# A change to a kernel

A Trainium2 kernel in raw Bass. Each change is traced through the code before it is run; then its result is given, and at the end why.

## The inputs

From the reference program:

~~~python
kernel_name = 'mk_gnn_resnorm_d4_gnn_r32_f2e241'
~~~

The reference program's inputs, by name, type and shape:

~~~text
x: float32 [3125, 128]
src: int32 [100000]
dst: int32 [100000]
L0_gnn_W: float32 [128, 128]
L0_gnn_b: float32 [128]
L0_gnn_a: float32 []
L1_gnn_W1_l: float32 [128, 128]
L1_gnn_b1: float32 [128]
L1_gnn_W1_r: float32 [128, 128]
L1_gnn_W2_l: float32 [128, 128]
L1_gnn_b2: float32 [128]
L1_gnn_W2_r: float32 [128, 128]
L2_gnn_weight: float32 [4, 128, 128]
L2_gnn_w_ih: float32 [384, 128]
L2_gnn_w_hh: float32 [384, 128]
L2_gnn_b_ih: float32 [384]
L2_gnn_b_hh: float32 [384]
L3_gnn_ctx: float32 [1, 64]
L3_gnn_W1: float32 [128, 128]
L3_gnn_b1: float32 [128]
L3_gnn_W2: float32 [128, 128]
L3_gnn_b2: float32 [128]
L3_gnn_Wg: float32 [64, 128]
L3_gnn_bg: float32 [128]
L3_gnn_Wb: float32 [64, 128]
~~~

## The kernel

This version passes the check below. Parts that the changes do not touch are left out, as marked.

~~~python
from contextlib import ExitStack
import concourse.bass as bass
from concourse import mybir
F32 = mybir.dt.float32
F16 = mybir.dt.float16
I32 = mybir.dt.int32
ALU = mybir.AluOpType
ACT = mybir.ActivationFunctionType
AX = mybir.AxisListType
D = 128
P = 125
N = 3125
NC = N // P
E = 100000
EC = E // P
W = 5
NWIN = N // W
WT, WP = 5, 125
WC = NC * W
SB, RB, GB = 8, 4, 4
SR = SB * RB
GS = SR * GB
EP, EJ = 100, 8
QW = 8
NQ = -(-NWIN // QW)
RING = 3
PLACE = 128
TW = SR + RB
MAXSLOT = NWIN * (EC + 1)
MAXROUND = MAXSLOT // SR + 1
HALF = 0.5
ROUND = 12582912.0
BLOCKS = (4, 4, 4, 4, 3, 3, 3)
START = [sum(BLOCKS[:b]) for b in range(len(BLOCKS))]
NB, CPB = len(BLOCKS), max(BLOCKS)
assert sum(BLOCKS) == NC and WT * WP == NWIN and NWIN % QW == 1 and GS == 128 and WC == P
SCALE = 4096.0
ROWB = 11.5
EPS = 1e-5
def chunks_of(b):
    return BLOCKS[b]
def build(nc, x_d, dst_d, edges_d, w0_d, b0_d, a_d, w1lt_d, b1_d, w1rt_d, w2lt_d, b2_d, w2rt_d,
          wpack_d, whht_d, gbias_d, bc_d, ctx_d, w31_d, b31_d, w32_d, rowin_d, wgb_d, out_d):
    wc_s = nc.dram_tensor("gate_weights", [4, D, 3 * D], F32, kind="Internal").ap()
    rows_s = nc.dram_tensor("gate_rows", [2, D], F32, kind="Internal").ap()
    x2_s = nc.dram_tensor("x2", [N, D], F32, kind="Internal").ap()
    keys_s = nc.dram_tensor("edge_keys", [EC + 2, 2 * P], F32, kind="Internal").ap()
    with ExitStack() as ctx:
        def sem(name):
            return ctx.enter_context(nc.semaphore(name))
        counts = ctx.enter_context(nc.sbuf_tensor("counts", [128, NC * N + 1], F16))
        ATX = counts[0:P + 1, 0:NC * N].rearrange("p (c d) -> p c d", c=NC)
        AT = ATX[0:P]
        before_counts = counts.bitcast(F32)
        def pre(off, count, parts=128):
            return before_counts[0:parts, off:off + count]
        ARENA = 56576
        arena = ctx.enter_context(nc.sbuf_tensor("arena", [128, ARENA // 4], F32))
        def at(off, count, dt=F32, parts=128):
            size = 2 if dt == F16 else 4
            assert off % 4 == 0 and off + count * size <= ARENA, (off, count)
            words = -(-count * size // 4)
            v = arena[0:parts, off // 4:off // 4 + words]
            return (v if dt == F32 else v.bitcast(dt))[:, 0:count]
        O_XT, O_PA, O_PB, O_AG = 0, 12512, 31712, 44512
        O_XS, O_U, O_W = 46528, 48576, 50624
        O_ID, O_SM = 54208, 54720
        XT = at(O_XT, N)
        PA = [at(O_PA + 6400 * k, NC * D, F16, P).rearrange("p (c f) -> p c f", f=D) for k in range(2)]
        PB = [at(O_PB + 6400 * k, NC * D, F16, P).rearrange("p (c f) -> p c f", f=D) for k in range(2)]
        AG = at(O_AG, CPB * P)
        XS = at(O_XS, CPB * P)
        RX = at(O_XS, CPB * D, F32, P).rearrange("p (c f) -> p c f", f=D)
        U2 = [at(o, CPB * D, F32, P).rearrange("p (c f) -> p c f", f=D) for o in (O_U, O_PA + 12800)]
        U3 = [*U2, RX]
        XALL = at(O_PB, NC * D, F32, P).rearrange("p (c f) -> p c f", f=D)
        WA = at(O_W, D)
        WB = at(O_W + 512, D)
        BB = at(O_W + 1024, D, F32, P)
        T = at(O_W + 1536, CPB * D, F32, P).rearrange("p (c f) -> p c f", f=D)
        WCG = at(O_W, 3 * D)
        WHH = at(O_W + 1536, 3 * D)
        O_P3 = O_PA + 12800
        GR = at(O_XS, CPB * P)
        GZ = at(O_U, CPB * P)
        NX = at(O_P3 + 2048, CPB * P)
        X3 = at(O_P3, CPB * D, F32, P).rearrange("p (c f) -> p c f", f=D)
        X2 = at(O_P3 + 4096, CPB * D, F32, P).rearrange("p (c f) -> p c f", f=D)
        ident = at(O_ID, D)
# ... lines 90 to 99 left out
        gb = small["gb"]
        sq, mx, sc, si, bd, bc = (small[k] for k in ("sq", "mx", "sc", "si", "bd", "bc"))
        ones = at(o, 2, F16, P)
        IH = at(o + 4, P, F16, P)
        EPSC = at(o + 256, 1, F32, P)
        FORE = START[NB - 1]
        DEGR = [at(O_AG, FORE * P, F16, NC), at(28000, (NC - FORE) * P, F16, NC)]
        LM = at(0, RB * 2 * SB * 128, F16, P).rearrange("p (r tj n k) -> p r tj n k", r=RB, tj=SB, k=2)
        IO2 = at(16384, 2 * P, F16, P).rearrange("p (n k) -> p n k", k=2)
        IOW = at(16896, 640, F16)
        CMP = at(18176, WT * GS, F16, WP).rearrange("p (t s) -> p t s", t=WT)
        EB = at(20456, 2 * P)
        two = EB.rearrange("p (e h) -> p e h", h=2)
        KN = at(22956, P)
        KR = at(23956, 2 * 2 * GS, F16, P)
        TABW = at(24992, 4 * GB * TW, I32, 1)
        ENDR = at(27296, NQ, I32, 1)
        DLT = at(27612, WT * 4, F16, WP).rearrange("p (t k) -> p t k", k=4)
        ADW = at(27652, 6, F16, WP)
        QDW = at(27664, 6, F16, WP)
        WK = at(27676, 1)
        CK = at(27680, 1)
        IDX = at(27684, 1, I32)
        SBASE = at(27692, 1)
        ZR = at(27696, 1)
        NRD = at(27700, 4, I32, 1)
        PRE = at(27716, WT, F32, WP)
        PCOL = at(27736, 1)
        ZZ = at(27740, 128, F16)
        WCT = pre(0, 12 * D)
        WGB = pre(1536, 2 * D, 64)
        WPK = pre(1792, 10 * D)
        GWT, WIHT = WPK[:, 0:4 * D], WPK[:, 4 * D:7 * D]
        di = pre(3072, EJ * P, EP).bitcast(I32)
        ROWS = pre(4072, WT * P, WP).bitcast(I32).rearrange("p (t e) -> p t e", t=WT)
        FW = pre(4700, EJ * NWIN // 2, EP).bitcast(F16).rearrange("p (j w) -> p j w", j=EJ)
        GW = pre(7200, EJ * NWIN // 2, EP).bitcast(F16).rearrange("p (j w) -> p j w", j=EJ)
        ONEF = pre(9700, WP, WP)
        TRI = pre(9825, WP, WP)
        STEP = pre(9950, WP, WP)
        CORNER = pre(10075, WP, WP)
        SHIFT = pre(10200, WP, WP)
        NEXT = pre(10325, WP, WP)
        MASK = pre(10450, 2 * EP, EP)
        DIAG = pre(10650, 2 * EP, EP)
        MSC = pre(10850, 2 * EP, EP)
        FROM = pre(11050, 64, WP).bitcast(F16)[:, 0:P]
        UPTO = pre(11114, 64, WP).bitcast(F16)[:, 0:P]
        HIT = pre(11178, 128, WP).bitcast(F16)[:, 0:2 * P].rearrange("p (h e) -> p h e", h=2)
        row = pre(11306, 4 * D, 1)
        ctxc = pre(11818, 1, 64)
        SQT = pre(11820, D)
        O16 = pre(11948, 64).bitcast(F16)
        PMA, PMB, SMA, SMB = (pre(12012 + 12 * i, 12, EP) for i in range(4))
        BASE = pre(12060, 2, EP)
        PM = pre(12062, EJ, EP)
        SM = pre(12070, EJ, EP)
        IWF = pre(12078, WT, WP)
        TB = pre(12083, WT, WP)
        FIX = pre(12088, WT, WP).bitcast(I32)
        FF = pre(12093, WT, WP)
        GF = pre(12098, WT + 1, WP)
        FL = pre(12104, 2 * WT, WP).rearrange("p (t h) -> p t h", h=2)
        XB = pre(12114, WT, WP)
        XG = pre(12119, WT, WP)
        CNT = pre(12124, WT, WP)
        V3 = pre(12129, 2 * WT, WP).rearrange("p (k t) -> p k t", k=2)
        XABS = pre(12160, NC * D, P)
        MI = pre(12144, WT, WP).bitcast(I32)
        EDG = pre(15400, 2 * EJ * P, EP).bitcast(I32).rearrange("p (e h) -> p e h", h=2)
        EKEY = pre(17400, 2 * EJ * P, EP).rearrange("p (e h) -> p e h", h=2)
        ECH = pre(19400, EJ * P, EP)
        NOKEY = pre(20400, 4 * P, 1)
        win = ctx.enter_context(nc.psum_tensor("windows", [128, 6 * 512], F32))
        places = win.bitcast(mybir.dt.uint8)
        ps = [win[:, 512 * i:512 * (i + 1)] for i in range(6)]
        ps += [ctx.enter_context(nc.psum_tensor(f"bank{i}", [128, 512], F32)) for i in range(6, 8)]
        names = (
# ... lines 178 to 182 left out
            "rounds_ready ends_ready "
# ... lines 184 to 191 left out
        S = {n: sem(n) for n in names}
        block = ctx.enter_context(nc.Block())
        STAGES = [("prep", None, PA), ("gcn0", PA, PB), ("sage1", PB, PA), ("sage2", PA, PB),
                  ("gru", PB, PA), ("gru", PA, PB), ("gru", PB, PA),
                  ("gru_last", PA, PB), ("gcn1", PB, PA), ("gcn2", PA, None)]
        NS = len(STAGES)
        gru_no = {4: 0, 5: 1, 6: 2, 7: 3}
        def cols(b):
            return P * START[b], P * chunks_of(b)
        plan = {}
        total = {}
        def event(name, key, inc=1):
            total[name] = total.get(name, 0) + inc
            plan[(name,) + key] = total[name]
# ... lines 206 to 244 left out
        def val(name, s, b=None):
            return plan[(name, s) if b is None else (name, s, b)]
        def before(name, s, b):
            keys = [(name, t, c) for t in range(s + 1) for c in range(NB) if (t, c) < (s, b)]
            for k in reversed(keys):
                if k in plan:
                    return plan[k]
            return None
        @block.sync
        def _(sp):
            sp.dma_start(di, dst_d.rearrange("(p f) -> p f", p=EP)).then_inc(S["edges_in"], 16)
            sp.dma_start(EDG.rearrange("p e h -> p (e h)"),
                         edges_d[0:EC, :].rearrange("(p j) i -> p (j i)", p=EP)).then_inc(S["pairs_in"], 16)
            sp.dma_start(WPK, wpack_d).then_inc(S["wpack_in"], 16)
            sp.dma_start(WGB, wgb_d).then_inc(S["vectors_in"], 16)
            sp.dma_start(ctxc, ctx_d).then_inc(S["vectors_in"], 16)
            sp.dma_start(row[:, 0:2 * D], rowin_d).then_inc(S["vectors_in"], 16)
            sp.dma_start(gb, gbias_d).then_inc(S["vectors_in"], 16)
            sp.dma_start(bc, bc_d).then_inc(S["vectors_in"], 16)
            sp.dma_start(ab, a_d.rearrange("(a b) -> a b", a=1).to_broadcast([P, 1])).then_inc(S["vectors_in"], 16)
            sp.dma_start(XALL, x_d.rearrange("(c p) f -> p c f", p=P)).then_inc(S["x_in"], 16)
            sp.wait_ge(S["nokey_ready"], 1)
            sp.dma_start(keys_s[EC:EC + 2, :].rearrange("(a j) i -> a (j i)", a=1), NOKEY).then_inc(S["ekey_stored"], 16)
            sp.wait_ge(S["ekey_ready"], 1)
            sp.dma_start(keys_s[0:EC, :].rearrange("(p j) i -> p (j i)", p=EP),
                         EKEY.rearrange("p e h -> p (e h)")).then_inc(S["ekey_stored"], 16)
            sp.wait_ge(S["wc_done"], 4)
            sp.dma_start(wc_s.rearrange("l p i -> p l i"),
                         WCT.rearrange("p (l i) -> p l i", l=4)).then_inc(S["wc_kept"], 16)
            sp.wait_ge(S["rows_done"], 1)
            sp.dma_start(rows_s, row[:, 2 * D:4 * D]).then_inc(S["rows_kept"], 16)
            sp.wait_ge(S["rows_kept"], 16)
            sp.wait_ge(S["wc_kept"], 16)
# ... lines 278 to 335 left out
        CONST_ALL = 17
        @block.gpsimd
        def _(pool):
            def const(ins):
                ins.then_inc(S["consts"], 1)
                count[0] += 1
# ... lines 342 to 354 left out
            assert count[0] == CONST_ALL
            pool.iota(MI, [[WP, WT]], base=0, channel_multiplier=1).then_inc(S["library"], 1)
            chunks = dst_d.rearrange("(c e) -> c e", e=P)
            pool.wait_ge(S["rows_asked"], 1)
# ... lines 359 to 362 left out
            def gather():
                pool.indirect_dma_start(EB, None, keys_s,
                                        bass.IndirectOffsetOnAxis(ap=IDX, axis=1)).then_inc(S["gather_in"], 16)
# ... lines 366 to 369 left out
            pool.partition_all_reduce(sq, sq, 128, bass.bass_isa.ReduceOp.add).then_inc(S["sums_done"], 1)
            pool.wait_ge(S["max_ready"], 1)
            pool.partition_all_reduce(mx, mx, 128, bass.bass_isa.ReduceOp.max).then_inc(S["max_done"], 1)
            pool.wait_ge(S["rounds_ready"], 1)
            groups = pool.value_load(NRD[0:1, 1:2], min_val=EC // GS, max_val=MAXROUND // GB)
            with pool.Fori(0, groups) as g:
# ... lines 376 to 380 left out
        def _(dve):
            n = [0]
            made = {}
            def step(ins, name=None):
                if name is None:
                    n[0] += 1
                    ins.then_inc(S["dve_step"], 1)
                    dve.wait_ge(S["dve_step"], n[0])
                else:
                    made[name] = made.get(name, 0) + 1
                    ins.then_inc(S[name], 1)
                    dve.wait_ge(S[name], made[name])
# ... lines 393 to 434 left out
            dve.wait_ge(S["chunks_ready"], 1)
            dve.scalar_tensor_tensor(EKEY[:, :, 1], ECH, -float(P), EDG[:, :, 1], ALU.mult, ALU.add)
            dve.scalar_tensor_tensor(EKEY[:, :, 0], EDG[:, :, 0], float(NC), ECH, ALU.mult, ALU.add).then_inc(S["ekey_ready"], 1)
            dve.wait_ge(S["first_mm"], 1)
            dve.tensor_scalar(FIX, ps[5][0:WP, 0:WT], float(EC - 1), None, ALU.min).then_inc(S["rows_asked"], 1)
            step(dve.tensor_scalar(FF, ps[5][0:WP, 0:WT], float(EC - 1), None, ALU.min))
            dve.wait_ge(S["diag_mm"], 2)
# ... lines 442 to 449 left out
            ioe = IOW[0:WP, 0:WP]
# ... lines 451 to 453 left out
            step(dve.tensor_scalar(STEP, ioe, PCOL[0:WP], 1.0, ALU.subtract, ALU.is_equal))
            dve.wait_ge(S["consts"], CONST_ALL)
            dve.tensor_tensor(STEP, ident[0:WP, 0:WP], STEP, ALU.subtract)
# ... lines 457 to 459 left out
            dve.tensor_scalar(TRI, ioe, PCOL[0:WP], None, ALU.is_gt)
            dve.wait_ge(S["wpack_in"], 16)
# ... lines 462 to 478 left out
            dve.tensor_scalar(V3[:, 0, :], FL[:, :, 0], -2.0, 2.0 * P, ALU.mult, ALU.add)
# ... lines 480 to 482 left out
            step(dve.tensor_scalar(CNT, CNT, 1.0, None, ALU.max), "cnt_ready")
            step(dve.tensor_scalar(XG, IWF, 1.0 / (QW * RING), -0.5 + 0.5 / (QW * RING), ALU.mult, ALU.add))
            step(dve.tensor_scalar(XG, XG, ROUND, ROUND, ALU.add, ALU.subtract))
            step(dve.scalar_tensor_tensor(XG, XG, float(QW * RING), IWF, ALU.mult, ALU.is_equal))
            step(dve.tensor_scalar(ADW[:, 0:WT], XG, -4.0 * PLACE * QW * RING, 4.0 * PLACE, ALU.mult, ALU.add))
            dve.memset(ADW[0:1, 0:1], 0.0)
            dve.wait_ge(S["library"], 1)
            step(dve.tensor_scalar(MI, MI, QW - 1, None, ALU.bitwise_and))
            step(dve.tensor_scalar(QDW[:, 0:WT], MI, 0.0, None, ALU.is_equal))
            dve.wait_ge(S["cnt_mm"], 1)
            step(dve.tensor_copy(PRE, ps[4][0:WP, 0:WT]))
            step(dve.tensor_tensor(V3[:, 1, :], FF, PRE, ALU.subtract), "first_ready")
            def windows_of(g):
                if not isinstance(g, int) or g > 0:
                    dve.wait_ge(S["tables_mm"], g)
                for t in range(WT):
                    i = dve.tensor_scalar(CMP[:, t, :], IOW[0:WP, 0:GS], PRE[:, t:t + 1], None, ALU.is_ge)
                i.then_inc(S["cmp_done"], 1)
            def rows_of(g):
                dve.wait_ge(S["tables_mm"], g + 1)
                if not isinstance(g, int) or g > 0:
                    dve.wait_ge(S["wk_ready"], g)
                dve.tensor_scalar(CK, ps[6][:, 2:3], SBASE, float(EC), ALU.add, ALU.min).then_inc(S["ck_ready"], 1)
                dve.tensor_scalar(WK, ps[6][:, 0:1], float(NC), None, ALU.mult).then_inc(S["wk_ready"], 1)
                dve.wait_ge(S["ck_ready"], g + 1)
                dve.scalar_tensor_tensor(IDX, CK, 2.0 * P, ps[6][:, 1:2], ALU.mult, ALU.add).then_inc(S["idx_ready"], 1)
                dve.tensor_copy(TABW[:, bass.ds((g & 3) * (GB * TW), GB * TW)],
                                ps[6][0:1, 8:8 + GB * TW]).then_inc(S["tables_read"], 1)
                dve.wait_ge(S["tables_read"], g + 1)
                dve.tensor_scalar(SBASE, SBASE, float(GS), None, ALU.add)
                dve.tensor_scalar(PRE, PRE, -float(GS), None, ALU.add)
            def keys_of(g):
                dve.wait_ge(S["gather_in"], 16 * (g + 1))
                dve.wait_ge(S["wk_ready"], g + 1)
                if not isinstance(g, int) or g > 0:
                    dve.wait_ge(S["kr_mm"], g)
                dve.tensor_scalar(KN, two[:, :, 0], WK, None, ALU.subtract).then_inc(S["keys_made"], 1)
            def turned_of(g):
                dve.wait_ge(S["kr_mm"], g + 1)
                dve.tensor_scalar(KR[:, bass.ds((g & 1) * (2 * GS), 2 * GS)].rearrange(
                                      "p (b t s) -> p t b s", t=2, s=SB),
                                  ps[7][0:P, 0:2 * GS].rearrange("p (t b s) -> p t b s", t=2, s=SB),
                                  2000.0, -2000.0, ALU.min, ALU.max).then_inc(S["kr_kept"], 1)
            windows_of(0)
            step(dve.memset(SBASE, 0.0))
            step(dve.tensor_copy(SBASE, PCOL))
            dve.wait_ge(S["delta_mm"], 1)
            step(dve.tensor_copy(DLT[:, :, 1:3], ps[5][0:WP, 0:2 * WT].rearrange("p (k t) -> p t k", k=2)), "delta_ready")
            step(dve.tensor_scalar(NRD[:, 2:3], ps[4][0:1, WT:WT + 1], -1.0, None, ALU.add))
            dve.tensor_scalar(NRD[:, 1:2], NRD[:, 2:3], 7, None, ALU.logical_shift_right)
            step(dve.tensor_scalar(NRD[:, 3:4], NRD[:, 2:3], 5, None, ALU.logical_shift_right))
            step(dve.tensor_scalar(NRD[:, 0:1], NRD[:, 3:4], 1.0, None, ALU.add), "rounds_ready")
            dve.tensor_scalar(ENDR[:, 0:NQ - 1], ps[5][0:1, 17:16 + NQ], float(SR), None, ALU.add)
            step(dve.tensor_scalar(ENDR[:, NQ - 1:NQ], NRD[:, 0:1], float(SR), float(SR), ALU.mult, ALU.add),
                 "ends_ready")
            dve.tensor_copy(IO2, IOW[0:P, 0:P].rearrange("p (n k) -> p n k", k=1).broadcast_to([P, P, 2]))
            rows_of(0)
            dve.wait_ge(S["rows_mm"], 1)
            dve.tensor_tensor(row[:, 2 * D:3 * D], ps[3][0:1, 0:D], row[:, 0:D], ALU.add).then_inc(S["gate_pre"], 1)
            dve.wait_ge(S["vectors_in"], 16 * 6)
            dve.tensor_tensor(gb[:, 0:2], gb[:, 0:2], gb[:, 3:5], ALU.add)
            dve.scalar_tensor_tensor(mx[:, 0:2], bc, -1.0, bc, ALU.mult, ALU.max)
            step(dve.memset(mx[:, 2:3], 0.0))
            dve.wait_ge(S["x_abs"], 1)
            step(dve.tensor_reduce(mx[0:P, 2:3], XABS, AX.X, ALU.max), "max_ready")
# ... lines 548 to 551 left out
            def hot(turn, first=0, last=RB):
                for r in range(first, last):
                    dve.wait_ge(S["slots_done"], turn * SR + (r + 1) * SB)
                    key = KR[:, bass.ds((turn & (2 * GB - 1)) * (2 * SR) + r * 2 * SB, 2 * SB)]
                    dve.tensor_tensor(LM[:, r, :, 0:P, :],
                                      IO2.rearrange("p (a n) k -> p a n k", a=1).broadcast_to([P, SB, P, 2]),
                                      key.rearrange("p (j a k) -> p j a k", a=1, k=2).broadcast_to([P, SB, P, 2]),
                                      ALU.is_equal).then_inc(S["hot_ready"], 1)
            keys_of(0)
            turned_of(0)
            rounds = dve.value_load(NRD[0:1, 0:1], min_val=EC // SR, max_val=MAXROUND)
            groups = dve.value_load(NRD[0:1, 1:2], min_val=EC // GS, max_val=MAXROUND // GB)
            with dve.Fori(0, groups) as g:
# ... lines 565 to 570 left out
                hot(g * GB + 3, 0, RB // 2)
                keys_of(g + 1)
                hot(g * GB + 3, RB // 2)
                turned_of(g + 1)
            with dve.Fori(0, dve.snap(rounds - groups * GB, min_val=1, max_val=GB)) as i:
                dve.wait_ge(S["kr_kept"], groups + 1)
                hot(groups * GB + i)
            dve.wait_ge(S["max_done"], 1)
# ... lines 579 to 593 left out
            def wait(name, v):
                if v:
                    dve.wait_ge(S[name], v)
# ... lines 597 to 610 left out
            step(dve.memset(EPSC, EPS))
            dve.wait_ge(S["win_kept"], -(-FORE * P // (QW * W)))
            for b in range(NB - 1):
                loops(1, b)
            def degrees(h):
                cs = (slice(0, FORE), slice(FORE, NC))[h]
                dve.wait_ge(S["deg_mm"], h + 1)
                deg = ps[7 - h][0:P, cs]
                dve.tensor_scalar(sd[:, cs], deg, 1.0, None, ALU.add).then_inc(S["deg_plus"], 1)
                step(dve.tensor_scalar(s1[:, cs], deg, 1.0, None, ALU.max))
                dve.reciprocal(s1[:, cs], s1[:, cs])
                dve.wait_ge(S["deg_root"], h + 1)
                step(dve.reciprocal(dinv[:, cs], sd[:, cs]))
                step(dve.tensor_scalar(dsc[:, cs], dinv[:, cs], sc[0:P, 0:1], None, ALU.mult), "dsc_ready")
            def lower(b):
                wait("upper_done", b + 1)
                for c in range(START[b], START[b] + chunks_of(b)):
                    i = dve.scalar_tensor_tensor(PA[1][:, c, :], XALL[:, c, :], dsc[:, c:c + 1], PA[0][:, c, :],
                                                 ALU.mult, ALU.subtract)
                i.then_inc(S["parts_done"], 1)
# ... lines 631 to 639 left out
            def each(m, fn, name=None):
                for j in range(m):
                    ins = fn(j)
                step(ins, name)
            def norm(s, b, v, m, name=None):
                each(m, lambda j: dve.bn_stats(st[:, j, :], v[:, j, :]))
                each(m, lambda j: dve.bn_aggr(mv[:, j, :], st[:, j, :]), "var_ready")
                wait("sd_ready", val("sd_ready", s, b))
                step(dve.reciprocal(rs[:, 0:m], rs[:, 0:m]))
                each(m, lambda j: dve.tensor_scalar(v[:, j, :], v[:, j, :], mv[:, j, 0:1], rs[:, j:j + 1],
                                                    ALU.subtract, ALU.mult), name)
            def split2(v, cs, out, scale=SCALE):
                step(dve.tensor_scalar(out[0][:, cs, :], v, scale, None, ALU.mult))
                step(dve.scalar_tensor_tensor(out[1][:, cs, :], v, scale, out[0][:, cs, :], ALU.mult,
                                              ALU.subtract), "parts_done")
# ... lines 655 to 663 left out
                def own(v, j):
                    return v[:, c0 + j:c0 + j + 1]
# ... lines 666 to 731 left out
            def rest(s, b):
                m, c0 = chunks_of(b), START[b]
                cs = slice(c0, c0 + m)
                u, t = U3[b % 3][:, 0:m, :], T[:, 0:m, :]
                if b >= 3:
                    wait(f"out_stored{b % 3}", val(f"out_stored{b % 3}", s, b - 3))
                step(dve.tensor_tensor(t, PB[0][:, cs, :], PB[1][:, cs, :], ALU.add))
                each(m, lambda j: dve.scalar_tensor_tensor(u[:, j, :], t[:, j, :], sd[:, c0 + j:c0 + j + 1], BB,
                                                           ALU.mult, ALU.add))
# ... lines 741 to 757 left out
        def _(pe):
            pe.wait_ge(S["consts"], 2)
            pe.wait_ge(S["iota_ready"], 1)
            pe.matmul(ps[4][:, 0:1], IOW[0:1, 0:128], O16[0:1, 0:1], start=True, stop=True).then_inc(S["col_mm"], 1)
            pe.wait_ge(S["diag_ready"], 1)
            pe.matmul(ps[4][0:EP, 0:EP], ONEF[0:EP, 0:EP], DIAG[:, 0:EP], start=True, stop=True).then_inc(S["diag_mm"], 1)
            def count_hits(to, what, ready, done):
                pe.matmul(to[0:WP, 0:WT], ZZ[:, 0:WP], ZZ[:, 0:WT], start=True, stop=False, skip_group_check=True)
                for j in range(EJ):
                    pe.wait_ge(S[ready], j + 1)
                    for t in range(WT):
                        i = pe.matmul(to[0:WP, t:t + 1], what[:, j, t * WP:(t + 1) * WP], O16[0:EP, 0:1],
                                      start=False, stop=j == EJ - 1, skip_group_check=True)
                i.then_inc(S[done], 1)
# ... lines 772 to 781 left out
            pe.wait_ge(S["ends_known"], 1)
            pe.matmul(ps[6][0:WP, 0:WT], SHIFT, GF[:, 0:WT], start=True, stop=False)
            pe.matmul(ps[6][0:WP, 0:WT], NEXT, GF[:, 1:WT + 1], start=False, stop=True).then_inc(S["shift_mm"], 1)
            pe.matmul(ps[4][0:WP, 0:WT + 1], ZZ[:, 0:WP], ZZ[:, 0:WT + 1], start=True, stop=False, skip_group_check=True)
            pe.wait_ge(S["cnt_ready"], 1)
            for t in range(1, WT):
                pe.matmul(ps[4][0:WP, t:WT], ONEF, CNT[:, 0:WT - t], start=False, stop=False, skip_group_check=True)
            pe.matmul(ps[4][0:WP, 0:WT], TRI, CNT, start=False, stop=True, skip_group_check=True)
            for t in range(WT):
                i = pe.matmul(ps[4][0:WP, WT:WT + 1], ONEF, CNT[:, t:t + 1], start=False, stop=t == WT - 1,
                              skip_group_check=True)
            i.then_inc(S["cnt_mm"], 1)
            pe.wait_ge(S["first_ready"], 1)
            pe.matmul(ps[5][0:WP, 0:2 * WT], ZZ[:, 0:WP], ZZ[:, 0:2 * WT], start=True, stop=False, skip_group_check=True)
            for k in range(2):
                pe.matmul(ps[5][0:WP, k * WT + 1:(k + 1) * WT], CORNER, V3[:, k, 0:WT - 1], start=False, stop=False,
                          skip_group_check=True)
            pe.matmul(ps[5][0:WP, 0:2 * WT], STEP, V3.rearrange("p k t -> p (k t)"), start=False, stop=True,
                      skip_group_check=True)
            o_ = 16
            for t in range(WT):
                f = -t * WP % QW
                m = len(range(f, WP, QW))
                i = pe.matmul(ps[5][0:1, o_:o_ + m], PRE[:, t:t + 1], ident[0:WP, f:WP:QW], start=False,
                              stop=True, skip_group_check=True)
                o_ += m
            i.then_inc(S["delta_mm"], 1)
            def tables(g):
                pe.wait_ge(S["cmp_done"], g + 1)
                if not isinstance(g, int) or g > 0:
                    pe.wait_ge(S["tables_read"], g)
                for t in range(WT):
                    pe.matmul(ps[6][:, 0:3], CMP[:, t, :], DLT[:, t, 0:3], start=t == 0, stop=t == WT - 1,
                              skip_group_check=True)
                rows = ps[6][0:1, 8:8 + GB * TW].rearrange("p (r s) -> p r s", s=TW)
                for t in range(WT):
                    pe.matmul(rows[:, :, RB:TW], ADW[:, t:t + 1], CMP[:, t, :].rearrange("p (r s) -> p r s", s=SR),
                              start=t == 0, stop=t == WT - 1, skip_group_check=True)
                for t in range(WT):
                    i = pe.matmul(rows[:, :, 0:RB], QDW[:, t:t + 1],
                                  CMP[:, t, SB - 1:GS:SB].rearrange("p (r s) -> p r s", s=RB),
                                  start=t == 0, stop=t == WT - 1, skip_group_check=True)
                i.then_inc(S["tables_mm"], 1)
            def turn_keys(g):
                pe.wait_ge(S["keys_made"], g + 1)
                if not isinstance(g, int) or g > 0:
                    pe.wait_ge(S["kr_kept"], g)
                pe.transpose(ps[7][0:P, 0:GS], two[:, :, 1], ident)
                i = pe.transpose(ps[7][0:P, GS:2 * GS], KN, ident)
                i.then_inc(S["kr_mm"], 1)
            pe.wait_ge(S["delta_ready"], 1)
            tables(0)
            pe.wait_ge(S["vectors_in"], 16 * 6)
            pe.wait_ge(S["wc_done"], 4)
            pe.matmul(ps[3][0:1, 0:D], ctxc, WGB[:, 0:D], start=True, stop=True)
            pe.matmul(ps[3][0:1, D:2 * D], ctxc, WGB[:, D:2 * D], start=True, stop=True).then_inc(S["rows_mm"], 1)
            pe.wait_ge(S["rows_done"], 1)
            pe.wait_ge(S["ends_ready"], 1)
            for q in range(2 * RING):
                i = pe.matmul(ps[q][:, 0:4 * 128].rearrange("p (a b) -> p a b", a=4), ZZ,
                              ZZ.rearrange("p (a b) -> p a b", a=1).broadcast_to([128, 4, 128]),
                              start=True, stop=False, skip_group_check=True)
            i.then_inc(S["zeroed"], RING)
            pe.sem_inc(S["slots_done"], SR)
            turn_keys(0)
            rounds_made = [0]
            def add_up(turn, turned=None):
                table = [pe.alloc_register(f"pe_table{rounds_made[0]}_{j}") for j in range(TW)]
                pairs = [pe.alloc_register(f"pe_pairs{rounds_made[0]}_{j}") for j in range(RB)]
                rounds_made[0] += 1
                pe.load(table[0:TW - SB], TABW[0:1, bass.ds((turn & (4 * GB - 1)) * TW, TW - SB)])
                for r in range(RB):
                    if r == RB // 2 and turned is not None:
                        turn_keys(turned)
                    if r == RB - 1:
                        pe.load(table[TW - SB:TW], TABW[0:1, bass.ds((turn & (4 * GB - 1)) * TW + TW - SB, SB)])
                    to = [places[:, bass.ds(pe.snap(table[RB + r * SB + i], donate=True, min_val=0,
                                                    max_val=4 * PLACE * (QW * RING - 1), guaranteed_mod_val=0,
                                                    out_of_modulus=4), 4 * WC)].bitcast(F32) for i in range(SB)]
                    for ap in to:
                        pe.lower_ap(ap)
                    pe.reg_alu(pairs[r], table[r], 1, ALU.max)
                    begun = pe.snap(pairs[r], min_val=1, max_val=NQ)
                    pe.wait_ge(S["hot_ready"], turn * RB + r + 1)
                    pe.wait_ge(S["zeroed"], begun)
                    for i in range(SB):
                        pe.matmul(to[i], LM[:, r, i // 2, :, i % 2], LM[:, r, SB // 2 + i // 2, 0:WC, i % 2],
                                  start=False, stop=False, skip_group_check=True).then_inc(S["slots_done"], 1)
            rounds = pe.value_load(NRD[0:1, 0:1], min_val=EC // SR, max_val=MAXROUND)
            groups = pe.value_load(NRD[0:1, 1:2], min_val=EC // GS, max_val=MAXROUND // GB)
            with pe.Fori(0, groups) as g:
# ... lines 873 to 877 left out
                add_up(g * GB + 3, g + 1)
            with pe.Fori(0, pe.snap(rounds - groups * GB, min_val=1, max_val=GB)) as i:
                pe.wait_ge(S["tables_read"], groups + 1)
                add_up(groups * GB + i)
            for h, (f, l) in enumerate(((0, FORE), (FORE, NC))):
# ... lines 883 to 887 left out
            def wait(name, v):
                if v:
                    pe.wait_ge(S[name], v)
            def spmm(s, b, first=0, last=NC):
                pin = STAGES[s][1]
                o_, m = cols(b)
# ... lines 894 to 939 left out
            def turn_new(s, b):
                if STAGES[s][0].startswith("gru"):
                    wait("nx_ready", val("nx_ready", s, b))
                    prev = (s, b - 1) if b else (s - 1, NB - 1)
                    if STAGES[prev[0]][0] == "gru":
                        wait("parts_done", val("parts_done", *prev))
                    elif b:
                        wait("tn_free", val("tn_free", *prev))
                    for j in range(chunks_of(b)):
                        i = pe.transpose(ps[6][0:P, j * D:(j + 1) * D], NX[:, j * P:(j + 1) * P], ident)
                    i.then_inc(S["tn_done"], 1)
            def turn_rows(s, b):
                if ("tf_done", s, b) in plan:
                    wait("u_ready", val("u_ready", s, b))
                    wait("xt_ready", before("xt_ready", s, b))
                    v = X3 if STAGES[s][0] == "gru_last" else U2[b % 2]
                    for j in range(chunks_of(b)):
                        i = pe.transpose(ps[7][:, j * P:(j + 1) * P], v[:, j, :], ident[0:P, 0:P])
                    i.then_inc(S["tf_done"], 1)
# ... lines 959 to 1010 left out
            def eight(half):
                return win[:, 1024 * half:1024 * (half + 1)].rearrange("p (m x) -> p m x", m=QW)[:, :, 0:WC]
            def keep(q, half):
                end = act.value_load(ENDR[0:1, bass.ds(q, 1)], min_val=SR, max_val=MAXSLOT + 2 * SR)
                act.wait_ge(S["slots_done"], end)
                act.activation(ATX[:, :, bass.ds(q * (QW * W), QW * W)].rearrange("p c (m d) -> p c m d", d=W),
                               eight(half)[0:P + 1].rearrange("p m (d c) -> p c m d", c=NC),
                               ACT.Copy, scale=HALF).then_inc(S["win_kept"], 1)
            def clear(q, half):
                act.wait_ge(S["win_kept"], q + 1)
                act.activation(eight(half), ZR.rearrange("p (a b) -> p a b", a=1).broadcast_to([128, QW, WC]),
                               ACT.Copy).then_inc(S["zeroed"], 1)
            def upper(blocks):
                for b in blocks:
                    for c in range(START[b], START[b] + chunks_of(b)):
                        i = act.activation(PA[0][:, c, :], XALL[:, c, :], ACT.Copy, scale=dsc[:, c:c + 1])
                    i.then_inc(S["upper_done"], 1)
# ... lines 1028 to 1048 left out
            def wait(name, v):
                if v:
                    act.wait_ge(S[name], v)
# ... lines 1052 to 1067 left out
            def keep_turned(s, b):
                if ("xt_ready", s, b) in plan:
                    o_, m = cols(b)
                    wait("tf_done", val("tf_done", s, b))
                    act.activation(XT[:, o_:o_ + m], ps[7][:, 0:m], ACT.Copy).then_inc(S["xt_ready"], 1)
# ... lines 1073 to 1104 left out
_OUT = ((N, D), "float32")
def kernel(**inputs):
# ... lines 1107 to 1110 left out
    def turned(name):
        return np.ascontiguousarray(g[name].T)
    def columns(name):
        return np.ascontiguousarray(g[name].reshape(-1, D).T)
# ... lines 1115 to 1132 left out
    for name, a in feeds:
        a = np.ascontiguousarray(a)
        arrays[f"in_{name}"] = a
        args.append(nc.dram_tensor(f"in_{name}", a.shape, mybir.dt.from_np(a.dtype), kind="ExternalInput").ap())
    out = nc.dram_tensor("out", _OUT[0], mybir.dt.from_np(np.dtype(_OUT[1])), kind="ExternalOutput").ap()
# ... lines 1138 to 1141 left out
~~~

## The check

Each version is built for the chip and then run in the instruction-level simulator with its race detector on. The run must end, and the outputs must be finite and agree with the reference within bounds. A version can fail by a data race, a semaphore race, a deadlock, NaN or inf, wrong values, a read of memory that it has not written, or a refusal by the build. The simulator fills memory that was never written with NaN and refuses most reads of bytes that still belong to an earlier tile.

## Change 1, to the kernel above

~~~diff
--- before.py
+++ after.py
@@ -135,9 +135,7 @@
         FW = pre(4700, EJ * NWIN // 2, EP).bitcast(F16).rearrange("p (j w) -> p j w", j=EJ)
         GW = pre(7200, EJ * NWIN // 2, EP).bitcast(F16).rearrange("p (j w) -> p j w", j=EJ)
         ONEF = pre(9700, WP, WP)
-        TRI = pre(9825, WP, WP)
-        STEP = pre(9950, WP, WP)
-        CORNER = pre(10075, WP, WP)
+        TRI, SAME, LATER, CORNER = (pre(9825 + 64 * i, 64, WP).bitcast(F16)[:, 0:WP] for i in range(4))
         SHIFT = pre(10200, WP, WP)
         NEXT = pre(10325, WP, WP)
         MASK = pre(10450, 2 * EP, EP)
@@ -163,7 +161,8 @@
         XB = pre(12114, WT, WP)
         XG = pre(12119, WT, WP)
         CNT = pre(12124, WT, WP)
-        V3 = pre(12129, 2 * WT, WP).rearrange("p (k t) -> p k t", k=2)
+        VF, VS = (pre(12129 + 5 * i, WT, WP).bitcast(F16).rearrange("p (k t) -> p k t", k=2) for i in range(2))
+        CNTH = pre(12139, 3, WP).bitcast(F16)
         XABS = pre(12160, NC * D, P)
         MI = pre(12144, WT, WP).bitcast(I32)
         EDG = pre(15400, 2 * EJ * P, EP).bitcast(I32).rearrange("p (e h) -> p e h", h=2)
@@ -180,7 +179,7 @@
             "x_abs sums_ready sums_done max_ready max_done bounds_root scales_ready "
             "dve_step diag_ready diag_mm hits_ready first_mm last_ready last_mm rows_asked rows_in0 rows_in1 rows_in2 "
             "rows_in3 rows_in4 ends_known shift_mm cnt_ready cnt_mm first_ready delta_mm delta_ready "
-            "rounds_ready ends_ready "
+            "ends_mm rounds_ready ends_ready "
             "cmp_done tables_mm tables_read idx_ready gather_asked gather_in keys_made wk_ready ck_ready kr_mm kr_kept "
             "hot_ready slots_done zeroed win_kept "
             "deg_mm deg_plus deg_root dsc_ready upper_done "
@@ -432,9 +431,6 @@
             step(dve.tensor_tensor(SMA[:, 0:8], SMB[:, 0:8], SMB[:, 2:10], ALU.max))
             step(dve.tensor_tensor(SMB[:, 0:8], SMA[:, 0:8], SMA[:, 4:12], ALU.max))
             step(dve.tensor_scalar(DIAG[:, EP:2 * EP], ident[0:EP, 0:EP], SMB[:, 0:1], None, ALU.mult), "diag_ready")
-            dve.wait_ge(S["chunks_ready"], 1)
-            dve.scalar_tensor_tensor(EKEY[:, :, 1], ECH, -float(P), EDG[:, :, 1], ALU.mult, ALU.add)
-            dve.scalar_tensor_tensor(EKEY[:, :, 0], EDG[:, :, 0], float(NC), ECH, ALU.mult, ALU.add).then_inc(S["ekey_ready"], 1)
             dve.wait_ge(S["first_mm"], 1)
             dve.tensor_scalar(FIX, ps[5][0:WP, 0:WT], float(EC - 1), None, ALU.min).then_inc(S["rows_asked"], 1)
             step(dve.tensor_scalar(FF, ps[5][0:WP, 0:WT], float(EC - 1), None, ALU.min))
@@ -447,17 +443,37 @@
             for j in range(EJ):
                 dve.tensor_scalar(GW[:, j, :], IOW[0:EP, 0:NWIN], SM[:, j:j + 1], None,
                                   ALU.is_gt).then_inc(S["last_ready"], 1)
+            dve.wait_ge(S["chunks_ready"], 1)
+            dve.scalar_tensor_tensor(EKEY[:, :, 1], ECH, -float(P), EDG[:, :, 1], ALU.mult, ALU.add)
+            dve.scalar_tensor_tensor(EKEY[:, :, 0], EDG[:, :, 0], float(NC), ECH, ALU.mult, ALU.add).then_inc(S["ekey_ready"], 1)
             ioe = IOW[0:WP, 0:WP]
             dve.tensor_scalar(FROM, ioe, -1.0, float(P), ALU.mult, ALU.add)
             dve.tensor_scalar(UPTO, ioe, 1.0, None, ALU.add)
             dve.tensor_scalar(SHIFT, ioe, PCOL[0:WP], -1.0, ALU.subtract, ALU.is_equal)
-            step(dve.tensor_scalar(STEP, ioe, PCOL[0:WP], 1.0, ALU.subtract, ALU.is_equal))
+            step(dve.tensor_scalar(LATER, ioe, PCOL[0:WP], 1.0, ALU.subtract, ALU.is_equal))
             dve.wait_ge(S["consts"], CONST_ALL)
-            dve.tensor_tensor(STEP, ident[0:WP, 0:WP], STEP, ALU.subtract)
+            dve.tensor_scalar(LATER, LATER, -1.0, None, ALU.mult)
+            dve.tensor_scalar(SAME, ioe, PCOL[0:WP], None, ALU.is_equal)
             dve.tensor_scalar(CORNER[:, 0:1], PCOL[0:WP], float(WP - 1), -1.0, ALU.is_equal, ALU.mult)
             dve.memset(NEXT[0:1, WP - 1:WP], 1.0)
             dve.memset(DLT[0:1, 0, 0:1], 0.0)
+            dve.memset(CNTH[:, WT:WT + 1], 0.0)
             dve.tensor_scalar(TRI, ioe, PCOL[0:WP], None, ALU.is_gt)
+            dve.tensor_copy(VF[:, 1, :], FF)
+            dve.tensor_copy(SBASE, PCOL)
+            dve.tensor_copy(IO2, IOW[0:P, 0:P].rearrange("p (n k) -> p n k", k=1).broadcast_to([P, P, 2]))
+            step(dve.tensor_scalar(XG, IWF, 1.0 / (QW * RING), -0.5 + 0.5 / (QW * RING), ALU.mult, ALU.add))
+            step(dve.tensor_scalar(XG, XG, ROUND, ROUND, ALU.add, ALU.subtract))
+            step(dve.scalar_tensor_tensor(XG, XG, float(QW * RING), IWF, ALU.mult, ALU.is_equal))
+            step(dve.tensor_scalar(ADW[:, 0:WT], XG, -4.0 * PLACE * QW * RING, 4.0 * PLACE, ALU.mult, ALU.add))
+            dve.memset(ADW[0:1, 0:1], 0.0)
+            dve.wait_ge(S["library"], 1)
+            step(dve.tensor_scalar(MI, MI, QW - 1, None, ALU.bitwise_and))
+            step(dve.tensor_scalar(QDW[:, 0:WT], MI, 0.0, None, ALU.is_equal))
+            dve.wait_ge(S["vectors_in"], 16 * 6)
+            dve.tensor_tensor(gb[:, 0:2], gb[:, 0:2], gb[:, 3:5], ALU.add)
+            dve.scalar_tensor_tensor(mx[:, 0:2], bc, -1.0, bc, ALU.mult, ALU.max)
+            step(dve.memset(mx[:, 2:3], 0.0))
             dve.wait_ge(S["wpack_in"], 16)
             for j in range(3):
                 w = WPK[:, (7 + j) * D:(8 + j) * D]
@@ -476,22 +492,17 @@
             step(dve.scalar_tensor_tensor(GF[:, 0:WT], ps[7][0:WP, 0:WT], float(P), XG, ALU.mult, ALU.add), "ends_known")
             step(dve.tensor_scalar(XB, FL[:, :, 0], 1.0 / P, -1.0 + 0.5 - 0.5 / P, ALU.mult, ALU.add))
             step(dve.tensor_tensor(XB, XB, FF, ALU.subtract))
-            dve.tensor_scalar(V3[:, 0, :], FL[:, :, 0], -2.0, 2.0 * P, ALU.mult, ALU.add)
+            dve.tensor_scalar(VF[:, 0, :], FL[:, :, 0], -2.0, 2.0 * P, ALU.mult, ALU.add)
+            dve.tensor_scalar(VS[:, 0, :], FL[:, :, 0], -2.0, 2.0 * P, ALU.mult, ALU.add)
             dve.wait_ge(S["shift_mm"], 1)
             step(dve.scalar_tensor_tensor(CNT, ps[6][0:WP, 0:WT], 1.0 / P, XB, ALU.mult, ALU.add))
             step(dve.tensor_scalar(CNT, CNT, ROUND, ROUND, ALU.add, ALU.subtract))
-            step(dve.tensor_scalar(CNT, CNT, 1.0, None, ALU.max), "cnt_ready")
-            step(dve.tensor_scalar(XG, IWF, 1.0 / (QW * RING), -0.5 + 0.5 / (QW * RING), ALU.mult, ALU.add))
-            step(dve.tensor_scalar(XG, XG, ROUND, ROUND, ALU.add, ALU.subtract))
-            step(dve.scalar_tensor_tensor(XG, XG, float(QW * RING), IWF, ALU.mult, ALU.is_equal))
-            step(dve.tensor_scalar(ADW[:, 0:WT], XG, -4.0 * PLACE * QW * RING, 4.0 * PLACE, ALU.mult, ALU.add))
-            dve.memset(ADW[0:1, 0:1], 0.0)
-            dve.wait_ge(S["library"], 1)
-            step(dve.tensor_scalar(MI, MI, QW - 1, None, ALU.bitwise_and))
-            step(dve.tensor_scalar(QDW[:, 0:WT], MI, 0.0, None, ALU.is_equal))
+            step(dve.tensor_scalar(CNTH[:, 0:WT], CNT, 1.0, None, ALU.max), "cnt_ready")
+            step(dve.tensor_tensor(VS[:, 1, :], FF, CNTH[:, 0:WT], ALU.add), "first_ready")
+            dve.wait_ge(S["rows_mm"], 1)
+            dve.tensor_tensor(row[:, 2 * D:3 * D], ps[3][0:1, 0:D], row[:, 0:D], ALU.add).then_inc(S["gate_pre"], 1)
             dve.wait_ge(S["cnt_mm"], 1)
             step(dve.tensor_copy(PRE, ps[4][0:WP, 0:WT]))
-            step(dve.tensor_tensor(V3[:, 1, :], FF, PRE, ALU.subtract), "first_ready")
             def windows_of(g):
                 if not isinstance(g, int) or g > 0:
                     dve.wait_ge(S["tables_mm"], g)
@@ -510,6 +521,8 @@
                                 ps[6][0:1, 8:8 + GB * TW]).then_inc(S["tables_read"], 1)
                 dve.wait_ge(S["tables_read"], g + 1)
                 dve.tensor_scalar(SBASE, SBASE, float(GS), None, ALU.add)
+                if isinstance(g, int) and g == 0:
+                    dve.wait_ge(S["ends_mm"], 1)
                 dve.tensor_scalar(PRE, PRE, -float(GS), None, ALU.add)
             def keys_of(g):
                 dve.wait_ge(S["gather_in"], 16 * (g + 1))
@@ -524,31 +537,24 @@
                                   ps[7][0:P, 0:2 * GS].rearrange("p (t b s) -> p t b s", t=2, s=SB),
                                   2000.0, -2000.0, ALU.min, ALU.max).then_inc(S["kr_kept"], 1)
             windows_of(0)
-            step(dve.memset(SBASE, 0.0))
-            step(dve.tensor_copy(SBASE, PCOL))
             dve.wait_ge(S["delta_mm"], 1)
             step(dve.tensor_copy(DLT[:, :, 1:3], ps[5][0:WP, 0:2 * WT].rearrange("p (k t) -> p t k", k=2)), "delta_ready")
             step(dve.tensor_scalar(NRD[:, 2:3], ps[4][0:1, WT:WT + 1], -1.0, None, ALU.add))
             dve.tensor_scalar(NRD[:, 1:2], NRD[:, 2:3], 7, None, ALU.logical_shift_right)
             step(dve.tensor_scalar(NRD[:, 3:4], NRD[:, 2:3], 5, None, ALU.logical_shift_right))
             step(dve.tensor_scalar(NRD[:, 0:1], NRD[:, 3:4], 1.0, None, ALU.add), "rounds_ready")
+            rows_of(0)
             dve.tensor_scalar(ENDR[:, 0:NQ - 1], ps[5][0:1, 17:16 + NQ], float(SR), None, ALU.add)
             step(dve.tensor_scalar(ENDR[:, NQ - 1:NQ], NRD[:, 0:1], float(SR), float(SR), ALU.mult, ALU.add),
                  "ends_ready")
-            dve.tensor_copy(IO2, IOW[0:P, 0:P].rearrange("p (n k) -> p n k", k=1).broadcast_to([P, P, 2]))
-            rows_of(0)
-            dve.wait_ge(S["rows_mm"], 1)
-            dve.tensor_tensor(row[:, 2 * D:3 * D], ps[3][0:1, 0:D], row[:, 0:D], ALU.add).then_inc(S["gate_pre"], 1)
-            dve.wait_ge(S["vectors_in"], 16 * 6)
-            dve.tensor_tensor(gb[:, 0:2], gb[:, 0:2], gb[:, 3:5], ALU.add)
-            dve.scalar_tensor_tensor(mx[:, 0:2], bc, -1.0, bc, ALU.mult, ALU.max)
-            step(dve.memset(mx[:, 2:3], 0.0))
-            dve.wait_ge(S["x_abs"], 1)
-            step(dve.tensor_reduce(mx[0:P, 2:3], XABS, AX.X, ALU.max), "max_ready")
             dve.wait_ge(S["gate_done"], 1)
             step(dve.tensor_tensor(row[:, 3 * D:4 * D], row[:, 2 * D:3 * D], row[:, D:2 * D], ALU.mult))
             dve.tensor_tensor(row[:, 3 * D:4 * D], row[:, 3 * D:4 * D], ps[3][0:1, D:2 * D],
                               ALU.add).then_inc(S["rows_done"], 1)
+            rounds = dve.value_load(NRD[0:1, 0:1], min_val=EC // SR, max_val=MAXROUND)
+            groups = dve.value_load(NRD[0:1, 1:2], min_val=EC // GS, max_val=MAXROUND // GB)
+            dve.wait_ge(S["x_abs"], 1)
+            step(dve.tensor_reduce(mx[0:P, 2:3], XABS, AX.X, ALU.max), "max_ready")
             def hot(turn, first=0, last=RB):
                 for r in range(first, last):
                     dve.wait_ge(S["slots_done"], turn * SR + (r + 1) * SB)
@@ -559,8 +565,6 @@
                                       ALU.is_equal).then_inc(S["hot_ready"], 1)
             keys_of(0)
             turned_of(0)
-            rounds = dve.value_load(NRD[0:1, 0:1], min_val=EC // SR, max_val=MAXROUND)
-            groups = dve.value_load(NRD[0:1, 1:2], min_val=EC // GS, max_val=MAXROUND // GB)
             with dve.Fori(0, groups) as g:
                 dve.wait_ge(S["kr_kept"], g + 1)
                 hot(g * GB)
@@ -568,9 +572,9 @@
                 hot(g * GB + 1)
                 rows_of(g + 1)
                 hot(g * GB + 2)
-                hot(g * GB + 3, 0, RB // 2)
+                hot(g * GB + 3, 0, 1)
                 keys_of(g + 1)
-                hot(g * GB + 3, RB // 2)
+                hot(g * GB + 3, 1)
                 turned_of(g + 1)
             with dve.Fori(0, dve.snap(rounds - groups * GB, min_val=1, max_val=GB)) as i:
                 dve.wait_ge(S["kr_kept"], groups + 1)
@@ -779,33 +783,27 @@
             for l in range(4):
                 pe.matmul(ps[l][:, 0:3 * D], GWT[:, l * D:(l + 1) * D], WIHT, start=True,
                           stop=True).then_inc(S["wc_mm"], 1)
+            pe.wait_ge(S["vectors_in"], 16 * 6)
+            pe.wait_ge(S["wc_done"], 4)
+            pe.matmul(ps[3][0:1, 0:D], ctxc, WGB[:, 0:D], start=True, stop=True)
+            pe.matmul(ps[3][0:1, D:2 * D], ctxc, WGB[:, D:2 * D], start=True, stop=True).then_inc(S["rows_mm"], 1)
             pe.wait_ge(S["ends_known"], 1)
             pe.matmul(ps[6][0:WP, 0:WT], SHIFT, GF[:, 0:WT], start=True, stop=False)
             pe.matmul(ps[6][0:WP, 0:WT], NEXT, GF[:, 1:WT + 1], start=False, stop=True).then_inc(S["shift_mm"], 1)
-            pe.matmul(ps[4][0:WP, 0:WT + 1], ZZ[:, 0:WP], ZZ[:, 0:WT + 1], start=True, stop=False, skip_group_check=True)
             pe.wait_ge(S["cnt_ready"], 1)
-            for t in range(1, WT):
-                pe.matmul(ps[4][0:WP, t:WT], ONEF, CNT[:, 0:WT - t], start=False, stop=False, skip_group_check=True)
-            pe.matmul(ps[4][0:WP, 0:WT], TRI, CNT, start=False, stop=True, skip_group_check=True)
-            for t in range(WT):
-                i = pe.matmul(ps[4][0:WP, WT:WT + 1], ONEF, CNT[:, t:t + 1], start=False, stop=t == WT - 1,
+            pe.matmul(ps[4][0:WP, 0:WT + 1], TRI, CNTH[:, 0:WT + 1], start=True, stop=False, skip_group_check=True)
+            for t in range(1, WT + 1):
+                i = pe.matmul(ps[4][0:WP, t:WT + 1], O16[0:WP, 0:WP], CNTH[:, 0:WT + 1 - t], start=False, stop=t == WT,
                               skip_group_check=True)
             i.then_inc(S["cnt_mm"], 1)
             pe.wait_ge(S["first_ready"], 1)
-            pe.matmul(ps[5][0:WP, 0:2 * WT], ZZ[:, 0:WP], ZZ[:, 0:2 * WT], start=True, stop=False, skip_group_check=True)
+            pe.matmul(ps[5][0:WP, 0:2 * WT], SAME, VF.rearrange("p k t -> p (k t)"), start=True, stop=False,
+                      skip_group_check=True)
             for k in range(2):
-                pe.matmul(ps[5][0:WP, k * WT + 1:(k + 1) * WT], CORNER, V3[:, k, 0:WT - 1], start=False, stop=False,
+                pe.matmul(ps[5][0:WP, k * WT + 1:(k + 1) * WT], CORNER, VS[:, k, 0:WT - 1], start=False, stop=False,
                           skip_group_check=True)
-            pe.matmul(ps[5][0:WP, 0:2 * WT], STEP, V3.rearrange("p k t -> p (k t)"), start=False, stop=True,
-                      skip_group_check=True)
-            o_ = 16
-            for t in range(WT):
-                f = -t * WP % QW
-                m = len(range(f, WP, QW))
-                i = pe.matmul(ps[5][0:1, o_:o_ + m], PRE[:, t:t + 1], ident[0:WP, f:WP:QW], start=False,
-                              stop=True, skip_group_check=True)
-                o_ += m
-            i.then_inc(S["delta_mm"], 1)
+            pe.matmul(ps[5][0:WP, 0:2 * WT], LATER, VS.rearrange("p k t -> p (k t)"), start=False, stop=True,
+                      skip_group_check=True).then_inc(S["delta_mm"], 1)
             def tables(g):
                 pe.wait_ge(S["cmp_done"], g + 1)
                 if not isinstance(g, int) or g > 0:
@@ -831,12 +829,19 @@
                 i.then_inc(S["kr_mm"], 1)
             pe.wait_ge(S["delta_ready"], 1)
             tables(0)
-            pe.wait_ge(S["vectors_in"], 16 * 6)
-            pe.wait_ge(S["wc_done"], 4)
-            pe.matmul(ps[3][0:1, 0:D], ctxc, WGB[:, 0:D], start=True, stop=True)
-            pe.matmul(ps[3][0:1, D:2 * D], ctxc, WGB[:, D:2 * D], start=True, stop=True).then_inc(S["rows_mm"], 1)
+            o_ = 16
+            for t in range(WT):
+                f = -t * WP % QW
+                m = len(range(f, WP, QW))
+                i = pe.matmul(ps[5][0:1, o_:o_ + m], PRE[:, t:t + 1], ident[0:WP, f:WP:QW], start=False,
+                              stop=True, skip_group_check=True)
+                o_ += m
+            i.then_inc(S["ends_mm"], 1)
+            pe.wait_ge(S["rounds_ready"], 1)
+            rounds = pe.value_load(NRD[0:1, 0:1], min_val=EC // SR, max_val=MAXROUND)
+            groups = pe.value_load(NRD[0:1, 1:2], min_val=EC // GS, max_val=MAXROUND // GB)
+            pe.wait_ge(S["ends_ready"], 1)
             pe.wait_ge(S["rows_done"], 1)
-            pe.wait_ge(S["ends_ready"], 1)
             for q in range(2 * RING):
                 i = pe.matmul(ps[q][:, 0:4 * 128].rearrange("p (a b) -> p a b", a=4), ZZ,
                               ZZ.rearrange("p (a b) -> p a b", a=1).broadcast_to([128, 4, 128]),
@@ -845,14 +850,12 @@
             pe.sem_inc(S["slots_done"], SR)
             turn_keys(0)
             rounds_made = [0]
-            def add_up(turn, turned=None):
+            def add_up(turn):
                 table = [pe.alloc_register(f"pe_table{rounds_made[0]}_{j}") for j in range(TW)]
                 pairs = [pe.alloc_register(f"pe_pairs{rounds_made[0]}_{j}") for j in range(RB)]
                 rounds_made[0] += 1
                 pe.load(table[0:TW - SB], TABW[0:1, bass.ds((turn & (4 * GB - 1)) * TW, TW - SB)])
                 for r in range(RB):
-                    if r == RB // 2 and turned is not None:
-                        turn_keys(turned)
                     if r == RB - 1:
                         pe.load(table[TW - SB:TW], TABW[0:1, bass.ds((turn & (4 * GB - 1)) * TW + TW - SB, SB)])
                     to = [places[:, bass.ds(pe.snap(table[RB + r * SB + i], donate=True, min_val=0,
@@ -867,15 +870,14 @@
                     for i in range(SB):
                         pe.matmul(to[i], LM[:, r, i // 2, :, i % 2], LM[:, r, SB // 2 + i // 2, 0:WC, i % 2],
                                   start=False, stop=False, skip_group_check=True).then_inc(S["slots_done"], 1)
-            rounds = pe.value_load(NRD[0:1, 0:1], min_val=EC // SR, max_val=MAXROUND)
-            groups = pe.value_load(NRD[0:1, 1:2], min_val=EC // GS, max_val=MAXROUND // GB)
             with pe.Fori(0, groups) as g:
                 pe.wait_ge(S["tables_read"], g + 1)
                 add_up(g * GB)
                 tables(g + 1)
                 add_up(g * GB + 1)
                 add_up(g * GB + 2)
-                add_up(g * GB + 3, g + 1)
+                turn_keys(g + 1)
+                add_up(g * GB + 3)
             with pe.Fori(0, pe.snap(rounds - groups * GB, min_val=1, max_val=GB)) as i:
                 pe.wait_ge(S["tables_read"], groups + 1)
                 add_up(groups * GB + i)
~~~

### Trace

1. The diff, hunk by hunk.
- `TRI, SAME, LATER, CORNER` become fp16 views at words 9825, 9889, 9953, 10017. `STEP` goes.
- `V3` becomes fp16 `VF`, `VS` at 12129 and 12134. `CNTH` is added at 12139.
- Semaphore `ends_mm` is added.
- DVE: the `EKEY` pair moves behind the `GW` loop.
- DVE: `LATER` and `SAME` are built. The `VF`, `SBASE`, `IO2`, `XG`/`ADW`/`QDW`, `gb` and `mx` work moves earlier.
- DVE: counts go to `CNTH`, `first_ready` comes before `PRE`, and the `gate_pre` add moves up.
- DVE: `rows_of(0)` waits on `ends_mm`. `rows_of(0)` moves before `ENDR`, and `max_ready` behind `rows_done`. The `value_load`s move up.
- DVE: `keys_of(g + 1)` comes after slot group r=0 of the fourth turn.
- PE: the ps[3] row products move up, the ps[4] and ps[5] sums are rewritten, and the window-end products follow `tables(0)`.
- PE: the `value_load`s move, and `turn_keys(g + 1)` precedes `add_up(g * GB + 3)`.

2. Space. The last fp16 square ends at 10017+64 = 10081, below `SHIFT` at 10200. Each has 128 halves and uses 125. `VF` covers 12129-12133, `VS` 12134-12138 and `CNTH` 12139-12141. `MI` starts at 12144, so no printed view overlaps.

3. Is the prefix sum in ps[4] still right? The first product, `TRI` with `CNTH[:, 0:WT + 1]`, `start=True`, writes columns 0..5. Column 5 takes the zero from `dve.memset(CNTH[:, WT:WT + 1], 0.0)`. Then t=1 adds counts 0..4 to columns 1..5, t=3 adds counts 0..2 to columns 3..5, and t=5 adds count 0 to column 5. Column j receives the totals of counts 0..j-1, and column 5 receives all five. That equals the old `PRE` and the old total. The start covers all six columns in all four quadrants, so each later product adds where a bit is set, as the Trainium skill's PSUM page states.

4. Is `O16[0:WP, 0:WP]` all ones? The view holds 128 halves on 128 partitions. Its memset is among the left-out const lines, and printed reads use column 0 only. A full memset matches the allocation of 64 words, but no printed line proves it; a residual risk stays. Timing: `cnt_ready` follows DVE's wait on `CONST_ALL`, so the const writes are complete.

5. Are the deltas the same? The old value was V[w]-V[w-1] with V1 = FF-PRE, that is FF[w]-FF[w-1]-CNT[w-1]. The new one is VF[w]-VS[w-1] with VS1 = FF+CNT, which is the same number. `SAME` gives row m its own VF. `LATER` is -1 where m-k=1. `CORNER` carries row 124 of column t-1 to row 0 of column t. Window 0 gets FF[0] alone, as before. Component 0 has VF=VS=250-2FL.

6. Is fp16 exact here? FF is at most 799, FF plus a window's chunk count stays below 2048 for ordinary windows, and 250-2FL is small. Integers to 2048 are exact in fp16, and PSUM holds fp32. Both operands of each new product are fp16, so no dtype mixes at PE.

7. Who writes each operand before its read? `VF[:, 1, :]` copies `FF`, which a `step` completed. `LATER` is waited by `step` and then negated in place. `VF[:, 0, :]` and `VS[:, 0, :]` precede `cnt_ready`; `VS[:, 1, :]` carries `first_ready`. DVE is strict FIFO, so PE's `first_ready` wait follows all of them. `CORNER`'s other columns must be zeroed under its own name by a left-out const, and the fp16 view makes that memset cover exactly the new bytes.

8. `PRE` is now copied after `first_ready`; can PE read it too early? The window-end products stand behind `delta_ready` and, in `tables(0)`, `cmp_done` of 1. Both come after `step(dve.tensor_copy(PRE, ...))`. Can `PRE` be changed under them? At g=0 `dve.wait_ge(S["ends_mm"], 1)` precedes the subtraction. PE reaches that increment after `tables(0)`, which waits only `cmp_done` at g=0. No cycle.

9. Bank ps[5]. DVE reads columns 0..9 for `DLT` after `delta_mm`, and PE writes columns 16 up only after `delta_ready`. DVE's `ENDR` read follows `ends_mm`, and PE's clear of ps[5] follows `ends_ready`. No collision. The `SAME` start cleared the bank's bits, so `start=False` writes at 16 and above overwrite.

10. Banks ps[3], ps[4], ps[6]. The row products wait `wc_done` 4. DVE reads them for `gate_pre` and `rows_done`, and the clear waits `rows_done`. The total in ps[4] is read before `rounds_ready`. `tables(1)` waits `tables_read` 1, after the reads of columns 0..2.

11. Could the earlier wait on `wc_done` block PE before `shift_mm`? The incrementing instruction is left out. On DVE everything after `ends_known` is printed up to the old `rows_mm` wait and holds no `wc_done`, so a DVE producer would lie ahead of `ends_known`. An ACT producer needs `wc_mm`, already issued. ACT's order (gates lines) is left out, so that part rests unseen.

12. DVE now waits `gate_done` before it gives `max_ready`. Would ACT need `max_done` first? DVE waits `max_done` only after the loops, and `bounds_root` belongs to that later part by its name. ACT's order is left out, so this stays a small deadlock risk. `gate_pre` itself is given before `cnt_mm` is waited on, with its row inputs covered by the earlier `vectors_in` wait.

13. Moved constants. The `XG` scratch is rewritten before `GF` uses it only if its other computation is in the left-out lines after the `wpack_in` wait. That value depends on gathered rows, for which `FROM`/`UPTO` are first built just above, so it should come later. Each `XG` use is closed by `step`. `IO2` (16384-16884) ends below `IOW` at 16896, and `LM` ends at 16384. `SBASE` gets all 128 lanes from `PCOL`. `MI` is closed by the `library` wait, and `mx[:, 2:3]` is zeroed before the reduce.

14. `EKEY` later: `first_mm` and `diag_mm` come from PE, which waits for neither `ekey_ready` nor `chunks_ready` in the printed lines. SP's weight and vector loads are issued before its `ekey_ready` wait. No printed cycle.

15. Loops. PE enters `turn_keys(g+1)` with `slots_done` = 32+32(4g+3). DVE's r=0 slot group needs 32(4g+3)+8: at g=0 that is 104 against 128. So DVE reaches `keys_of(g+1)`, which gives `keys_made` g+2. Its `kr_mm` wait is g+1, already met. The rest of turn 4g+3 needs at most 32(4g+3)+32, 128 at g=0, also met. `turned_of` then gets `kr_mm` g+2. Middle and last groups differ only by the offset.

16. `KR`: `turned_of(g+1)` writes half (g+1)&1, while turns 4g..4g+3 read the other half. ps[7] is rewritten only after `kr_kept` g+1. `KN` keeps its `kr_mm` guard on the printed side; one for `EB` would stand in Pool's loop, which is left out.

17. `value_load` on PE follows `rounds_ready`; on DVE it follows the same `step`. `NRD` is not written again.

18. Weighing: no printed line yields a fault. The riskiest new access is PE's late read of `PRE`, closed by `dve.wait_ge(S["ends_mm"], 1)`. Residual doubts are ACT's unseen order, `O16`'s width and the `XG` scratch. The forecast is a pass.

Verdict before the run: it passes the check (chance of passing: 83 in 100).

### Result

The version passed the check. It also gave the right result on a Trainium2 chip.

## Why change 1 passed

A near version failed with a data race:

~~~text
RaceCondition: Single-core race (core 0)
WRITE(arena) without proper synchronization with prior op READ(arena) which is PE instruction #119, but this WRITE is only synchronized with PE instructions through #118.
Prior Instruction I-2796 :  PE Matmult out=[dt.float32@windows_set+2576:[[3072, 1], [1, 16]]] in=[dt.float32@arena_set+13552:[[14144, 125], [8, 16]], dt.float32@arena_set+6929:[[14144, 125], [1, 1]]] start_tensor_calc=False stop_tensor_calc=True tile_size=(128, 32) tile_position=(0, 0) 
[cut]
~~~

From that version to this one:

~~~diff
--- before.py
+++ after.py
@@ -522,4 +522,6 @@
                 dve.wait_ge(S["tables_read"], g + 1)
                 dve.tensor_scalar(SBASE, SBASE, float(GS), None, ALU.add)
+                if isinstance(g, int) and g == 0:
+                    dve.wait_ge(S["ends_mm"], 1)
                 dve.tensor_scalar(PRE, PRE, -float(GS), None, ALU.add)
             def keys_of(g):
@@ -543,5 +545,4 @@
             step(dve.tensor_scalar(NRD[:, 0:1], NRD[:, 3:4], 1.0, None, ALU.add), "rounds_ready")
             rows_of(0)
-            dve.wait_ge(S["ends_mm"], 1)
             dve.tensor_scalar(ENDR[:, 0:NQ - 1], ps[5][0:1, 17:16 + NQ], float(SR), None, ALU.add)
             step(dve.tensor_scalar(ENDR[:, NQ - 1:NQ], NRD[:, 0:1], float(SR), float(SR), ALU.mult, ALU.add),
~~~

The weakest place is `PRE`. This change puts the window-end products, which read `PRE[:, t:t + 1]`, after `tables(0)` on PE. It also puts `rows_of(0)`, which ends by subtracting `GS` from `PRE`, ahead of `ENDR` on DVE. The first `tables_mm` increment comes before those products, so it cannot cover their reads.

In the passing version `dve.wait_ge(S["ends_mm"], 1)` stands just before the subtraction. `ends_mm` is attached to the last of the five products. PE reaches them without needing the subtraction, because `tables(0)` waits only for `cmp_done`. The same wait also covers the later `ENDR` read of ps[5].

The near version waited only after `rows_of(0)`. Its message names a PE read at arena word 6929, which is 27716/4, the first column of `PRE`. The output at windows word 2576 is 5·512+16, the first window-end product. The printed part of the message does not identify the writing instruction. Between the two places of the wait stands only the `PRE` subtraction, so that is the write, ordered only through PE #118 while the read is #119.

The rule comes from the message and the code: a write on another engine must be ordered after the last read, as by a wait for an increment attached to that matmul or to a later one. The Trainium skill's architecture page says that engines synchronize only through semaphores. The passing version gave the right result on the chip; the near version on a chip is not run.

The trace in hindsight. The forecast was right. Step 8 decided it: it asked whether `PRE` can change under the window-end products and closed that with the `ends_mm` wait before the subtraction, the very line the near version misplaced. Recounted: slot needs 104 and 128 against 128 at g=0, and `IO2` ending at 16884. Steps 4, 7, 11, 12, 13 and 16 rested partly on left-out lines: the width of the `O16` memset, zeros in `CORNER`, ACT's order before `wc_done` and `max_done`, the `XG` scratch, and Pool's loop. The simulator pass settles these doubts for the check, and the chip run gave a right result, though neither displays the left-out lines.

To carry over. When matmuls that read an SBUF tile move behind a group whose semaphore used to cover them, check that the next in-place update of that tile is ordered after the last moved matmul, as by a wait for an increment attached to that matmul or to a later one.
